# Reordered projection and first-norm work in the edge pass, a shorter softmax carry section, and per-group softmax shares computed inside the aggregation pass

A Trainium2 kernel in raw Bass, reviewed for correctness before it was run.

## The reference

~~~python
import numpy as np
import jax
import jax.numpy as jnp
def _softmax(x, axis=-1):
    return jax.nn.softmax(x, axis=axis)
def _gelu(x):
    return jax.nn.gelu(x, approximate=True)
def _silu(x):
    return jax.nn.silu(x)
def _sigmoid(x):
    return jax.nn.sigmoid(x)
def _layernorm(x, axis=-1, eps=1e-05):
    m = jnp.mean(x, axis=axis, keepdims=True)
    v = jnp.var(x, axis=axis, keepdims=True)
    return (x - m) / jnp.sqrt(v + eps)
def _scatter_add(tgt, idx, src, axis=0):
    return tgt.at[idx].add(src)
def _segment_sum(src, seg, n):
    return jax.ops.segment_sum(src, seg, n)
kernel_name = 'mk_gnn_resnorm_d2_gnn_r32_39ccb6'
def setup_inputs(seed: int=0):
    np.random.seed(seed)
    _w = jnp.asarray
    def _rec_inputs():
        import jax
        import jax.numpy as jnp
        _gk = jax.random.key(seed)
        x = -0.000202 + 1 * jax.random.normal(jax.random.fold_in(_gk, 1), (50000, 128), jnp.float32)
        src = jax.random.randint(jax.random.fold_in(_gk, 2), (25000,), 0, 50000, jnp.int32)
        dst = jnp.minimum((50000 * jax.random.uniform(jax.random.fold_in(_gk, 3), (25000,)) ** 2.0).astype(jnp.int32), 49999)
        _o = jnp.argsort(dst, stable=True)
        src = src[_o]
        dst = dst[_o]
        edge_attr_64 = -9.77346e-05 + 0.999888 * jax.random.normal(jax.random.fold_in(_gk, 11), (25000, 64), jnp.float32)
        return (x, src, dst, edge_attr_64)
    x, src, dst, edge_attr_64 = _rec_inputs()
    def _L0_gnn_setup():
        import jax, jax.numpy as jnp
        import numpy as np
        N = 50000
        NE = 25000
        D = 128
        ED = 64
        H = 8
        HD = D // H
        key = jax.random.key(seed)
        ks = jax.random.split(key, 12)
        g = lambda k, shp: jax.random.normal(k, shp, jnp.float32) * 0.05
        return {'V': jax.random.normal(ks[0], (N, D), jnp.float32), 'E': jax.random.normal(ks[1], (NE, ED), jnp.float32), 'edge_index': jax.random.randint(ks[2], (2, NE), 0, N, jnp.int32), 'Wq': g(ks[3], (D, D)), 'bq': jnp.zeros((D,), jnp.float32), 'Wk': g(ks[4], (D, D)), 'bk': jnp.zeros((D,), jnp.float32), 'Wv': g(ks[5], (D, D)), 'bv': jnp.zeros((D,), jnp.float32), 'Wb': g(ks[6], (ED, 1)), 'bb': jnp.zeros((1,), jnp.float32), 'Wo': g(ks[7], (D, D)), 'bo': jnp.zeros((D,), jnp.float32)}
    _L0_gnn_all = _L0_gnn_setup()
    _L0_gnn_in = {k: v for k, v in _L0_gnn_all.items() if k in ('Wq', 'bq', 'Wk', 'bk', 'Wv', 'bv', 'Wb', 'bb', 'Wo', 'bo')}
    del _L0_gnn_all
    def _L1_gnn_setup():
        import jax, jax.numpy as jnp
        import numpy as np
        N_NODES = 50000
        N_EDGES = 25000
        D_IN = 128
        D_OUT = 128
        ALPHA = 0.2
        key = jax.random.key(seed)
        k1, k2, k3, k4 = jax.random.split(key, 4)
        x = jax.random.normal(k1, (N_NODES, D_IN), dtype=jnp.float32)
        W = jax.random.normal(k2, (D_IN, D_OUT), dtype=jnp.float32) * (1.414 / np.sqrt(D_IN))
        a = jax.random.normal(k3, (2 * D_OUT, 1), dtype=jnp.float32) * 0.1
        edge_index = jax.random.randint(k4, (2, N_EDGES), 0, N_NODES, dtype=jnp.int64)
        return {'x': x, 'W': W, 'a': a, 'edge_index': edge_index}
    _L1_gnn_all = _L1_gnn_setup()
    _L1_gnn_in = {k: v for k, v in _L1_gnn_all.items() if k in ('W', 'a')}
    del _L1_gnn_all
    return {'x': x, 'src': src, 'dst': dst, 'edge_attr_64': edge_attr_64, 'L0_gnn_Wq': _L0_gnn_in['Wq'], 'L0_gnn_bq': _L0_gnn_in['bq'], 'L0_gnn_Wk': _L0_gnn_in['Wk'], 'L0_gnn_bk': _L0_gnn_in['bk'], 'L0_gnn_Wv': _L0_gnn_in['Wv'], 'L0_gnn_bv': _L0_gnn_in['bv'], 'L0_gnn_Wb': _L0_gnn_in['Wb'], 'L0_gnn_bb': _L0_gnn_in['bb'], 'L0_gnn_Wo': _L0_gnn_in['Wo'], 'L0_gnn_bo': _L0_gnn_in['bo'], 'L1_gnn_W': _L1_gnn_in['W'], 'L1_gnn_a': _L1_gnn_in['a']}
def reference(x, src, dst, edge_attr_64, L0_gnn_Wq, L0_gnn_bq, L0_gnn_Wk, L0_gnn_bk, L0_gnn_Wv, L0_gnn_bv, L0_gnn_Wb, L0_gnn_bb, L0_gnn_Wo, L0_gnn_bo, L1_gnn_W, L1_gnn_a):
    import jax
    import jax.numpy as jnp
    def _L0_gnn_ref(V, E, edge_index, Wq, bq, Wk, bk, Wv, bv, Wb, bb, Wo, bo):
        import jax, jax.numpy as jnp
        import numpy as np
        N = 50000
        NE = 25000
        D = 128
        ED = 64
        H = 8
        HD = D // H
        src, dest = (edge_index[0], edge_index[1])
        Q = (V[src] @ Wq + bq).reshape(-1, H, HD)
        K = (V[dest] @ Wk + bk).reshape(-1, H, HD)
        Vv = (V[dest] @ Wv + bv).reshape(-1, H, HD)
        bias = E @ Wb + bb
        scores = jnp.einsum('ehd,ehd->eh', Q, K) / np.float32(np.sqrt(HD)) + bias
        m = jax.ops.segment_max(scores, dest, num_segments=N)
        ex = jnp.exp(scores - m[dest])
        den = jax.ops.segment_sum(ex, dest, num_segments=N)
        alpha = ex / den[dest]
        Hagg = jax.ops.segment_sum(alpha[..., None] * Vv, dest, num_segments=N)
        O = Hagg.reshape(N, H * HD) @ Wo + bo
        return O
    def _L1_gnn_ref(x, W, a, edge_index):
        import jax, jax.numpy as jnp
        import numpy as np
        N_NODES = 50000
        N_EDGES = 25000
        D_IN = 128
        D_OUT = 128
        ALPHA = 0.2
        h = x @ W
        src, dst = (edge_index[0], edge_index[1])
        a1 = a[:D_OUT, 0]
        a2 = a[D_OUT:, 0]
        s1 = h @ a1
        s2 = h @ a2
        e = jax.nn.leaky_relu(s1[src] + s2[dst], negative_slope=ALPHA)
        attention = jax.nn.softmax(e)
        msgs = attention[:, None] * h[src]
        output = jax.ops.segment_sum(msgs, dst, num_segments=N_NODES)
        return output
    edge_index = jnp.stack([src, dst])
    x = _layernorm(x + _L0_gnn_ref(x, edge_attr_64, edge_index, L0_gnn_Wq, L0_gnn_bq, L0_gnn_Wk, L0_gnn_bk, L0_gnn_Wv, L0_gnn_bv, L0_gnn_Wb, L0_gnn_bb, L0_gnn_Wo, L0_gnn_bo), axis=-1)
    x = _layernorm(x + _L1_gnn_ref(x, L1_gnn_W, L1_gnn_a, edge_index), axis=-1)
    return x
_drawn_inputs = setup_inputs
def setup_inputs(seed=0):
    import zlib
    import numpy as np
    out = dict(_drawn_inputs(seed))
    spreads = {'L0_gnn_bq': (0.0, 2.0),
     'L0_gnn_bk': (0.0, 2.0),
     'L0_gnn_bv': (0.0, 0.1),
     'L0_gnn_bo': (0.0, 0.1)}
    factors = {'edge_attr_64': 200.0,
     'L0_gnn_Wq': 200.0,
     'L0_gnn_Wk': 200.0,
     'L0_gnn_Wb': 200.0,
     'L1_gnn_W': 200.0,
     'L1_gnn_a': 200.0}
    for name, (base, spread) in spreads.items():
        noise = np.random.default_rng([zlib.crc32(name.encode()), seed]).standard_normal(out[name].shape)
        drawn = base * np.exp(spread * noise) if base else spread * noise
        out[name] = jnp.asarray(drawn.astype(out[name].dtype))
    for name, factor in factors.items():
        out[name] = (out[name] * factor).astype(out[name].dtype)
    return out
~~~

## The kernel before

This version passed the check below.

Parts that the change does not touch are left out, as marked.

~~~python
import concourse.bass as bass
from concourse import mybir
from contextlib import ExitStack
UNROLL = 4
class Step:
    def __init__(self, off, i=None):
        self.off, self.i = off, i
        self.u, self.w = off % 2, off % 4
        self.g = off if i is None else i * UNROLL + off
    def uses(self, ring):
        count = self.off // ring + 1
        return count if self.i is None else self.i * (UNROLL // ring) + count
    def back(self, k):
        return Step(self.off - k, self.i)
    def runs(self, groups):
        return self.i is not None or 0 <= self.off < groups
def gnn_kernel(nc, x, src, dst, edge_attr, Wq, bq, Wk, bk, Wv, bv, Wb, bb, Wo, bo, W1, a1, out):
    fp32 = mybir.dt.float32
    i32 = mybir.dt.int32
    bf16 = mybir.dt.bfloat16
    ALU = mybir.AluOpType
    ACT = mybir.ActivationFunctionType
    AX = mybir.AxisListType.X
    P = 128
    N, D = x.shape
    NE = src.shape[0]
    ED = edge_attr.shape[1]
    H = 8
    HD = D // H
    G = 4
    TILES = -(-NE // (P * G)) * G
    GROUPS = TILES // G
    EP = P * TILES
    LASTROW = NE - (P - 1) * TILES
    ROWS = (N // P // (GROUPS - 1))
    MAIN = P * ROWS * (GROUPS - 1)
    REST = (N - MAIN) // ROWS
    PEEL = 9
    LOOPS = (GROUPS - PEEL) // UNROLL
    assert (GROUPS - PEEL) % UNROLL == 0 and REST * ROWS == N - MAIN and REST <= P and 0 < LASTROW <= TILES
    GW = G * D
    BW = ROWS * D
    EPS = 1e-5
    BIG = 1e30
    SKIP = 1e5
    SLOPE = 0.2
    CH = H * TILES
    xd_rows = nc.dram_tensor("xd_rows", (EP, D), fp32).ap()
    x1d_rows = nc.dram_tensor("x1d_rows", (EP, D), fp32).ap()
    v_rows = nc.dram_tensor("v_rows", (EP, D), fp32).ap()
    h_rows = nc.dram_tensor("h_rows", (EP, D), fp32).ap()
    x1_table = nc.dram_tensor("x1_table", (N, D), fp32).ap()
    dst_pad = nc.dram_tensor("dst_pad", (EP + 2,), i32)
    def edge_view(a):
        return a.rearrange("(p t) d -> p (t d)", p=P)
    def node_chunk(a, s):
        if s.i is None and s.off == 0:
            return a[MAIN:N, :].rearrange("(p r) d -> p (r d)", r=ROWS)
        return a[0:MAIN, :].rearrange("(p k) d -> p (k d)", p=P)[:, bass.ds((s.g - 1) * BW, BW)]
    def chunk_parts(s):
        return REST if s.i is None and s.off == 0 else P
    with ExitStack() as ctx:
        def sb(name, shape, dt=fp32):
            return ctx.enter_context(nc.sbuf_tensor(name, shape, dt))
        def sem(name):
            return ctx.enter_context(nc.semaphore(name))
        def sems(name, ring):
            return [sem(f"{name}{u}") for u in range(ring)]
        bank = [ctx.enter_context(nc.psum_tensor(f"bank{i}", [P, 512], fp32)) for i in range(8)]
# ... lines 70 to 120 left out
        nstd = sb("nstd", [P, 2, 2, ROWS])
        nsc = sb("nsc", [P, 4, 4, ROWS])
        eps_cols = sb("eps_cols", [P, 2])
        score = sb("score", [P, H, TILES])
        run_max = sb("run_max", [P, H, TILES])
        tmp = sb("tmp", [P, H, TILES])
        weight = sb("weight", [P, H, TILES])
        decay = sb("decay", [P, H, TILES])
        run_sum = sb("run_sum", [P, H, TILES])
        share = sb("share", [P, TILES + G, H])
        ends = sb("ends", [P, 2, H])
        factor_row = sb("factor_row", [H, P])
        carry_row = sb("carry_row", [H, 2, P + 1])
        carry_in = sb("carry_in", [P, H])
        y = sb("y", [P, 2, GW])
        res = sb("res", [P, 4, GW])
        dots = sb("dots", [P, GW])
        dot4 = sb("dot4", [P, 4, G])
        yst = sb("yst", [P, G, 6])
# ... lines 140 to 179 left out
        node_twice, bias_ready = sem("node_twice"), sem("bias_ready")
        bias_chain, node_chain = sem("bias_chain"), sem("node_chain")
        node_loaded = sems("node_loaded", 2)
        node_var, node_std, node_ready, node_applied = (
            sem("node_var"), sem("node_std"), sem("node_ready"), sem("node_applied"))
        x1_stored, out_stored = sems("x1_stored", 2), sems("out_stored", 2)
        soft_chain, ends_ready, ends_T = sem("soft_chain"), sem("ends_ready"), sem("ends_T")
        row_ready, carry_T = sem("row_ready"), sem("carry_T")
        args_ready, exps_done = sem("args_ready"), sem("exps_done")
        share_done = sem("share_done")
        xd_back, v_back = sems("xd_back", 4), sems("v_back", 4)
        hv_done, hv_T, hv_Tsb, o_mm = sem("hv_done"), sem("hv_T"), sem("hv_Tsb"), sem("o_mm")
        c_var, c_std, c_fin_chain, node_fin_chain = sem("c_var"), sem("c_std"), sem("c_fin_chain"), sem("node_fin_chain")
        e_var, e_std, e_fin_chain = sem("e_var"), sem("e_std"), sem("e_fin_chain")
        c_chain, c_stats, c_applied, sd_chain, sd_done = (
            sem("c_chain"), sem("c_stats"), sem("c_applied"), sem("sd_chain"), sem("sd_done"))
        c_y = sem("c_y")
        c_scat, x1d_stored = sems("c_scat", 4), sems("x1d_stored", 4)
        d_idx, d_got, d_chain, d_done = sem("d_idx"), sems("d_got", 4), sem("d_chain"), sem("d_done")
        d_T, d_Tsb, h_mm, h_sb, h_stored = sem("d_T"), sem("d_Tsb"), sem("h_mm"), sem("h_sb"), sems("h_stored", 4)
        att_chain, max_col, max_T, max_one, max_b = (
# ... lines 201 to 211 left out
        def hold(eng, s, value):
            wait(eng, s, value)
            if not isinstance(value, int):
                eng.sem_inc(held_pool if eng is nc.gpsimd else held_dve, 1)
        def pipeline(eng, body, tail=0):
            for g in range(PEEL):
                body(Step(g))
# ... lines 219 to 223 left out
        class Chain:
            def __init__(self, eng, s, per_step, step=None):
                self.eng, self.sem, self.per, self.k = eng, s, per_step, 0
                self.base = 0 if step is None else step.g * per_step
            def put(self, ins):
                self.k += 1
                assert self.per is None or self.k <= self.per
                ins.then_inc(self.sem, 1)
                return self.k
            def see(self, k):
                hold(self.eng, self.sem, self.base + k)
            def link(self, ins):
                self.see(self.put(ins))
        T = lambda a, u, t: a[:, u, t * D:(t + 1) * D]
# ... lines 238 to 241 left out
        def _(sp):
# ... lines 243 to 256 left out
            sp.wait_ge(pad_in, 48)
            sp.dma_start(dst_raw[:, :], bass.AP(dst_pad, 0, [[TILES, P], [1, TILES + 2]])).then_inc(edges_in, 16)
            for tile, w in ((wq, Wq), (wk, Wk), (wv, Wv), (wo, Wo), (w1, W1)):
                sp.dma_start(tile[:, :], w).then_inc(consts_in, 16)
            for c, b in enumerate((bq, bk)):
                sp.dma_start(bcol[:, c:c + 1], b.rearrange("(p a) -> p a", a=1)).then_inc(consts_in, 16)
            sp.dma_start(bb_col[:, :], bb.rearrange("(p a) -> p a", a=1).to_broadcast([P, 1])).then_inc(consts_in, 16)
            sp.dma_start(wb_row[:, :], Wb.rearrange("e a -> a e").to_broadcast([P, ED])).then_inc(consts_in, 16)
            for c, b in enumerate((bv, bo)):
                sp.dma_start(bias_rows[:, c, :], b.rearrange("(a d) -> a d", a=1).to_broadcast([P, D]))\
# ... lines 267 to 275 left out
            def stage2(s):
                if s.runs(GROUPS):
                    wait(sp, node_applied, s.g - 1)
                    sp.dma_start(node_in[0:chunk_parts(s), s.u, :], node_chunk(x, s)).then_inc(node_loaded[s.u], 16)
                b = s.back(1)
# ... lines 281 to 319 left out
            def stage7(s):
                wait(sp, xa_done, s.g - 3)
                sp.dma_start(h_in[:, s.w, :], edge_view(h_rows)[:, bass.ds(s.g * GW, GW)]).then_inc(h_back[s.w], 16)
                wait(sp, e_y, s.g - 3)
                sp.dma_start(xd[:, s.w, :], edge_view(x1d_rows)[:, bass.ds(s.g * GW, GW)]).then_inc(x1d_back[s.w], 16)
            pipeline(sp, stage7)
            all_done(sp, out_stored, 1)
# ... lines 327 to 329 left out
        def _(pool):
# ... lines 331 to 340 left out
            pool.affine_select(out=head_sel[:, :], in_=head_sel[:, :], compare_op=ALU.is_ge, fill=0.0,
                               base=0, pattern=[[-HD, H]], channel_multiplier=1).then_inc(built, 1)
            pool.wait_ge(built, 3)
            pool.affine_select(out=head_sel[:, :], in_=head_sel[:, :], compare_op=ALU.is_ge, fill=0.0,
                               base=HD - 1, pattern=[[HD, H]], channel_multiplier=-1).then_inc(built, 1)
            def rows(tile, u, t):
                return tile[:, u, t * D:(t + 1) * D]
            def gather(tile, table, idx, u, t, done):
# ... lines 349 to 364 left out
            all_done(pool, x1_stored, 1)
            def stage4(s):
                hold(pool, c_applied, s.g + 1)
                for t in range(G):
# ... lines 369 to 392 left out
        def _(pe):
# ... lines 394 to 398 left out
            pe.wait_ge(prep, 1)
            for c in range(2):
                last = mm(bank[1][:, c * D:(c + 1) * D], a_wide[:, c, :], w1T[:, :], start=True, stop=True)
            last.then_inc(v_done, 1)
            def add_bias(to, k):
                mm(to[:, :], ones_bf[:, :], bias_parts[:, k, :].unsqueeze(1).to_broadcast([96, G, D]),
                   start=True, stop=False)
            def stage2(s):
                d, b = s.back(2), s.back(1)
                if d.runs(GROUPS):
                    wait(pe, prod_done, d.g + 1)
                    wait(pe, score_done, d.g - 1)
                    for t in range(G):
                        last = mm(bank[6 + d.u][:, t * H:(t + 1) * H], prodT[:, d.u, t * P:(t + 1) * P],
                                  head_sel[:, :], start=True, stop=True)
                    last.then_inc(s_done, 1)
                if b.runs(GROUPS):
                    wait(pe, xT_sb, b.g * 2 + 2)
                    wait(pe, q_sb, b.g)
                    wait(pe, prod_done, b.g)
                    mm(bank[4][:, :], wq[:, :], xsT[:, b.u, :], start=True, stop=True)
                    mm(bank[5][:, :], wk[:, :], xdT[:, b.u, :], start=True, stop=True).then_inc(qk_done, 1)
                    wait(pe, v_sb, b.g - 1)
                    add_bias(bank[b.u], 0)
                    for t in range(G):
                        last = mm(bank[b.u][:, t * D:(t + 1) * D], T(xdT, b.u, t), wv[:, :], start=False,
                                  stop=t == G - 1)
                    last.then_inc(v_mm, 1)
                if s.runs(GROUPS):
                    wait(pe, xT_sb, s.g * 2)
                    wait(pe, got_src[s.w], s.uses(4) * 16 * G)
                    for t in range(G):
                        tr(bank[2][:, t * P:(t + 1) * P], T(xs, s.w, t), ident[:, :])
                    wait(pe, got_dst[s.w], s.uses(4) * 16 * G)
                    for t in range(G):
                        last = tr(bank[3][:, t * P:(t + 1) * P], T(xd, s.w, t), ident[:, :])
                    last.then_inc(xT_done, 1)
            pe.wait_ge(prep, 2)
            pipeline(pe, stage2, 2)
            pe.wait_ge(v_sb, GROUPS)
            for k in range(2):
                pe.wait_ge(ends_ready, k + 1)
# ... lines 441 to 443 left out
                tr(bank[1][:, 0:H], carry_row[:, k, 0:P], ident[0:H, 0:H]).then_inc(carry_T, 1)
            def stage4(s):
                b = s.back(1)
                if b.runs(GROUPS):
# ... lines 448 to 451 left out
                        last = mm(bank[b.u][:, t * D:(t + 1) * D], T(hT, b.u, t), wo[:, :], start=False,
                                  stop=t == G - 1)
                    last.then_inc(o_mm, 1)
                if s.runs(GROUPS):
                    wait(pe, hv_done, s.g + 1)
                    wait(pe, hv_Tsb, s.g - 1)
                    for t in range(G):
                        last = tr(bank[2 + s.u][:, t * P:(t + 1) * P], T(hv, s.u, t), ident[:, :])
                    last.then_inc(hv_T, 1)
            pe.wait_ge(share_done, 1)
            pipeline(pe, stage4, 1)
            def stage5(s):
                b = s.back(1)
                if b.runs(GROUPS):
                    wait(pe, d_Tsb, b.g + 1)
                    wait(pe, h_sb, b.g - 1)
                    for t in range(G):
                        last = mm(bank[4 + b.u][:, t * D:(t + 1) * D], T(xsT, b.u, t), w1[:, :], start=True, stop=True)
                    last.then_inc(h_mm, 1)
                if s.runs(GROUPS):
                    wait(pe, d_got[s.w], s.uses(4) * 16 * G)
                    wait(pe, d_Tsb, s.g - 1)
                    for t in range(G):
# ... lines 475 to 479 left out
            pe.wait_ge(max_one, 1)
            mm(bank[3][:, 0:1], ones[0:1, :], max_all[:, :], start=True, stop=True).then_inc(max_b, 1)
            pe.wait_ge(exp_done, 1)
            mm(bank[4][:, 0:1], ones[:, :], exp_sum[:, :], start=True, stop=True)
            mm(bank[5][:, 0:P], ones[:, :], diag[:, :], start=True, stop=True).then_inc(sum_b, 1)
            pe.wait_ge(att_ready, 1)
            def stage7(s):
                wait(pe, x1d_back[s.w], s.uses(4) * 16)
                wait(pe, e_applied, s.g - 3)
                mm(bank[s.w][:, :], ident[:, :], xd[:, s.w, :], start=True, stop=False)
                wait(pe, r_chain, (s.g + 1) * G)
                mm(bank[s.w][:, :], ident[:, :], agg[:, s.u, :], start=False, stop=True).then_inc(e_y, 1)
            pipeline(pe, stage7)
            tr(bank[4][:, 0:P], T(agg, (GROUPS - 1) % 2, G - 1), ident[:, :]).then_inc(f_pe, 1)
# ... lines 494 to 496 left out
        def _(act):
            fn = nc.scalar.activation
            act.wait_ge(w1T_done, 1)
            fn(w1T[:, :], bank[0][:, 0:P], ACT.Copy).then_inc(w1T_sb, 1)
            def stage2(s):
                b = s.back(1)
                if b.runs(GROUPS):
                    n = chunk_parts(b)
                    wait(act, node_var, b.g + 1)
                    wait(act, node_ready, b.g - 1)
                    var = nmv[0:n, b.u, :, 1]
                    fn(nstd[0:n, b.u, 0, :], var, ACT.Sqrt, bias=eps_cols[0:n, 0:1])
                    fn(nstd[0:n, b.u, 1, :], var, ACT.Sqrt, bias=eps_cols[0:n, 1:2], scale=1.0 + EPS)\
                        .then_inc(node_std, 1)
                if b.runs(GROUPS):
                    wait(act, qk_done, b.g + 1)
                    wait(act, prod_done, b.g)
                    fn(qT[:, :], bank[4][:, :], ACT.Identity, bias=bcol[:, 0:1]).then_inc(q_sb, 1)
                    wait(act, node_ready, b.g + 1)
                    wait(act, x1_stored[b.u], b.back(2).uses(2) * 16)
                    wait(act, node_twice, b.g - 1)
                    for r in range(ROWS):
                        cols = slice(r * D, (r + 1) * D)
                        last = fn(node_x1[0:n, b.u, cols], node_in[0:n, b.u, cols], ACT.Identity,
                                  bias=nsc[0:n, b.w, 2, r:r + 1], scale=nsc[0:n, b.w, 0, r:r + 1])
                    last.then_inc(node_applied, 1)
                    wait(act, v_mm, b.g + 1)
                    wait(act, v_stored[b.u], b.back(2).uses(2) * 16)
                    fn(v_out[:, b.u, :], bank[b.u][:, :], ACT.Copy).then_inc(v_sb, 1)
                if s.runs(GROUPS):
                    wait(act, xT_done, s.g + 1)
                    wait(act, v_mm, s.g - 1)
                    fn(xsT[:, s.u, :], bank[2][:, :], ACT.Copy).then_inc(xT_sb, 1)
                    fn(xdT[:, s.u, :], bank[3][:, :], ACT.Copy).then_inc(xT_sb, 1)
            act.wait_ge(consts_in, 16 * 13)
            pipeline(act, stage2, 1)
            for k in range(3):
                act.wait_ge(args_ready, k + 1)
                e = (weight, decay, tmp)[k]
                fn(e[:, :, :], e[:, :, :], ACT.Exp).then_inc(exps_done, 1)
            act.wait_ge(share_done, 1)
            def apply(b, rows, stats, done, at, first_free):
                wait(act, stats, b.g + 1)
                first_free()
                fn(idx_slot[:, b.w, 0:G], at[:, bass.ds(b.g * G, G)], ACT.Copy)
                for t in range(G):
                    last = fn(T(res, b.w, t), rows[:, t * D:(t + 1) * D], ACT.Identity,
                              bias=ysc[:, b.u, 1, t:t + 1], scale=ysc[:, b.u, 0, t:t + 1])
                last.then_inc(done, 1)
            def deviation(b, var_ready, std_ready, stats):
                wait(act, var_ready, b.g + 1)
                wait(act, stats, b.g - 1)
                fn(ystd[:, b.u, :], ymv[:, b.u, :, 1], ACT.Sqrt, bias=eps_cols[:, 0:1]).then_inc(std_ready, 1)
            def stage4(s):
                b, a = s.back(3), s.back(1)
                if b.runs(GROUPS):
                    deviation(b, c_var, c_std, c_stats)
                if a.runs(GROUPS):
                    wait(act, hv_T, a.g + 1)
                    wait(act, o_mm, a.g - 1)
                    fn(hT[:, a.u, :], bank[2 + a.u][:, :], ACT.Copy).then_inc(hv_Tsb, 1)
                if b.runs(GROUPS):
                    def free():
                        wait(act, sd_done, b.g - 3)
                        wait(act, x1d_stored[b.w], b.back(4).uses(4) * 16)
                        wait(act, c_scat[b.w], b.back(4).uses(4) * 16 * G)
                    apply(b, y[:, b.u, :], c_stats, c_applied, at_last, free)
            pipeline(act, stage4, 3)
            def stage5(s):
                b = s.back(1)
                if s.runs(GROUPS):
                    wait(act, d_T, s.g + 1)
                    wait(act, h_mm, s.g - 1)
                    fn(xsT[:, s.u, :], bank[6 + s.u][:, :], ACT.Copy).then_inc(d_Tsb, 1)
                if b.runs(GROUPS):
                    wait(act, h_mm, b.g + 1)
                    wait(act, h_stored[b.w], b.back(4).uses(4) * 16)
                    fn(h_out[:, b.w, :], bank[4 + b.u][:, :], ACT.Copy).then_inc(h_sb, 1)
            pipeline(act, stage5, 1)
            act.wait_ge(neg_ready, 1)
            fn(att[:, :], logit[:, :], ACT.Exp, bias=neg_max[:, :], accum_out=exp_sum[:, :]).then_inc(exp_done, 1)
            act.wait_ge(att_ready, 1)
            all_done(act, x1d_stored, 1)
            all_done(act, c_scat, G)
            def stage7(s):
                b = s.back(3)
                if s.runs(GROUPS):
                    wait(act, h_back[s.w], s.uses(4) * 16)
                    wait(act, r_chain, (s.g - 1) * G)
                    for t in range(G):
                        last = fn(T(xa, s.u, t), T(h_in, s.w, t), ACT.Copy, scale=att[:, bass.ds(s.g * G + t, 1)])
                    last.then_inc(xa_done, 1)
                if b.runs(GROUPS):
                    deviation(b, e_var, e_std, e_stats)
                    apply(b, bank[b.w], e_stats, e_applied, at_last2,
                          lambda: wait(act, e_scat[b.w], b.back(4).uses(4) * 16 * G))
            pipeline(act, stage7, 3)
            act.wait_ge(f_dve, 3)
            fn(ystd[:, 0, 0:1], ymv[:, 0, 0, 1:2], ACT.Sqrt, bias=eps_cols[:, 0:1]).then_inc(f_act, 1)
            act.wait_ge(f_dve, 4)
            fn(total[:, :], y[:, 0, 0:D], ACT.Identity, bias=ysc[:, 0, 1, 0:1], scale=ysc[:, 0, 0, 0:1])\
                .then_inc(f_act, 1)
        @block.vector
        def _(dve):
            v = nc.vector
            chain = Chain(dve, prep_chain, None)
            v.memset(ones[:, :], 1.0)
            v.memset(eps_cols[:, 0:1], EPS)
            v.memset(eps_cols[:, 1:2], EPS * EPS)
            v.memset(dst_tab[:, TILES:], 0)
            v.memset(part[:, :], 0.0)
            v.memset(carryT[:, 0:1], 0.0)
            v.memset(carry_row[:, 0, 0:1], -BIG)
            v.memset(decay[:, :, 0:1], -BIG)
            v.memset(share[:, TILES:, :], 0.0)
            v.memset(carry_row[:, 1, 0:1], 0.0)
            dve.wait_ge(consts_in, 16 * 13)
            for c in range(2):
                last = v.tensor_copy(a_wide[:, c, :], a_col[:, c:c + 1].to_broadcast([P, P]))
            last.then_inc(prep, 1)
            v.memset(bias_parts[:, :, :], 0.0)
            v.memset(ones_bf[:, :], 1.0)
            chain.link(v.tensor_copy(bias_high[:, :, :], bias_rows[:, :, :]))
            v.tensor_copy(bias_parts[0:1, :, :], bias_high[0:1, :, :])
# ... lines 621 to 655 left out
            v.tensor_copy(v_src[:, :], bank[1][:, 0:D])
            v.tensor_copy(v_dst[:, :], bank[1][:, D:2 * D]).then_inc(prep, 1)
            def fetch_indices(s, both, ready):
                at = bass.ds((s.g + 2) * G, G)
                w = (s.w + 2) % 4
                last = v.tensor_copy(idx_slot[:, w, 0:G], src_tab[:, at])
                if both:
                    last = v.tensor_copy(idx_slot[:, w, G:2 * G], dst_tab[:, at])
                last.then_inc(ready, 1)
            def stage2(s):
                b, d = s.back(1), s.back(2)
                if b.runs(GROUPS):
                    nb = chunk_parts(b)
                    fin = Chain(dve, node_fin_chain, 1, b)
                    k = nsc[0:nb, b.w, :, :]
                    wait(dve, node_std, b.g + 1)
                    wait(dve, node_twice, b.g - 3)
                    inverse = fin.put(v.reciprocal(k[:, 0:2], nstd[0:nb, b.u, :, :]))
                    fin.see(inverse)
                    v.tensor_tensor(k[:, 3], nstd[0:nb, b.u, 0, :], k[:, 1], ALU.mult)
                    v.scalar_tensor_tensor(k[:, 2], nmv[0:nb, b.u, :, 0], -1.0, k[:, 0], ALU.mult, ALU.mult)\
                        .then_inc(node_ready, 1)
                if s.runs(GROUPS):
                    wait(dve, got_src[d.w], d.uses(4) * 16 * G)
                    wait(dve, got_dst[d.w], d.uses(4) * 16 * G)
                    fetch_indices(s, True, idx_ready)
                    n = chunk_parts(s)
# ... lines 683 to 686 left out
                    product = ec.put(v.tensor_tensor(mul, edge_in[:, cols].rearrange("p (t e) -> p t e", t=G),
                                                     wb_row[:, :].unsqueeze(1).to_broadcast([P, G, ED]), ALU.mult))
                    wait(dve, node_loaded[s.u], s.uses(2) * 16)
                    biased = c.put(v.tensor_tensor(yv, yv, bo_row[0:n, :].unsqueeze(1).to_broadcast([n, ROWS, D]),
                                                   ALU.add))
# ... lines 692 to 697 left out
                if b.runs(GROUPS):
                    wait(dve, q_sb, b.g + 1)
                    wait(dve, s_done, b.g - 1)
                    v.scalar_tensor_tensor(prodT[:, b.u, :], bank[5][:, :], bcol[:, 1:2], qT[:, :],
                                           ALU.add, ALU.mult).then_inc(prod_done, 1)
                if s.runs(GROUPS):
                    ec.see(total_e)
                    v.tensor_scalar(edge_bias[:, s.w, 1, :], edge_bias[:, s.w, 0, :], bb_col[:, :], None, ALU.add)\
                        .then_inc(bias_ready, 1)
                if d.runs(GROUPS):
                    wait(dve, s_done, d.g + 1)
                    wait(dve, bias_ready, d.g + 1)
                    v.scalar_tensor_tensor(score[:, :, bass.ds(d.g * G, G)],
                                           bank[6 + d.u][:, 0:G * H].rearrange("p (t h) -> p h t", t=G),
                                           float(HD) ** -0.5,
                                           edge_bias[:, d.w, 1, :].unsqueeze(1).to_broadcast([P, H, G]),
                                           ALU.mult, ALU.add).then_inc(score_done, 1)
                if s.runs(GROUPS):
                    c.see(stats)
                    for r in range(ROWS):
                        last = v.bn_aggr(nmv[0:n, s.u, r, :], nst[0:n, r, :])
                    last.then_inc(node_var, 1)
                if d.runs(GROUPS):
                    nd = chunk_parts(d)
                    rows = lambda a: a[0:nd, d.u, :].rearrange("p (r d) -> p r d", r=ROWS)
                    wait(dve, node_applied, d.g + 1)
                    wait(dve, out_stored[d.u], d.back(2).uses(2) * 16)
                    v.tensor_tensor(rows(node_out), rows(node_x1),
                                    nsc[0:nd, d.w, 3, :].unsqueeze(2).to_broadcast([nd, ROWS, D]), ALU.mult)\
                        .then_inc(node_twice, 1)
            fetch_indices(Step(-2), True, idx_ready)
            fetch_indices(Step(-1), True, idx_ready)
            dve.wait_ge(attr_in, 48)
            pipeline(dve, stage2, 2)
            flat = lambda a: a[:, :, :].rearrange("p h t -> p (h t)")
            along = lambda a: a.unsqueeze(1).to_broadcast([P, H, TILES])
            over = lambda a: a.unsqueeze(2).to_broadcast([P, H, TILES])
            c = Chain(dve, soft_chain, None)
            dve.wait_ge(score_done, GROUPS)
            c.link(v.tensor_tensor_scan(flat(run_max), flat(pen_local), flat(score), -BIG, ALU.add, ALU.max))
            v.tensor_copy(ends[:, 0, :], run_max[:, :, TILES - 1]).then_inc(ends_ready, 1)
            dve.wait_ge(ends_T, 1)
            c.link(v.tensor_copy(factor_row[:, :], bank[0][0:H, P:2 * P]))
            v.tensor_tensor_scan(carry_row[:, 0, 1:P + 1], factor_row[:, :], bank[0][0:H, 0:P], -BIG,
                                 ALU.add, ALU.max).then_inc(row_ready, 1)
            dve.wait_ge(carry_T, 1)
            c.link(v.tensor_copy(carry_in[:, :], bank[1][:, 0:H]))
            c.link(v.tensor_tensor(tmp[:, :, :], along(pen_first[:, :]), over(carry_in[:, :]), ALU.add))
            c.link(v.tensor_tensor(run_max[:, :, :], run_max[:, :, :], tmp[:, :, :], ALU.max))
            v.tensor_tensor(weight[:, :, :], score[:, :, :], run_max[:, :, :], ALU.subtract).then_inc(args_ready, 1)
            c.link(v.tensor_tensor(decay[:, :, 1:TILES], run_max[:, :, 0:TILES - 1], run_max[:, :, 1:TILES],
                                   ALU.subtract))
            v.tensor_tensor(decay[:, :, 1:TILES], decay[:, :, 1:TILES], pen_local[:, :, 1:TILES], ALU.add)\
                .then_inc(args_ready, 1)
            v.tensor_tensor(tmp[:, :, :], tmp[:, :, :], run_max[:, :, :], ALU.subtract).then_inc(args_ready, 1)
            dve.wait_ge(exps_done, 3)
            c.link(v.tensor_tensor_scan(flat(run_sum), flat(decay), flat(weight), 0.0, ALU.mult, ALU.add))
            v.tensor_copy(ends[:, 1, :], tmp[:, :, TILES - 1])
            v.tensor_copy(ends[:, 0, :], run_sum[:, :, TILES - 1]).then_inc(ends_ready, 1)
            dve.wait_ge(ends_T, 2)
            c.link(v.tensor_copy(factor_row[:, :], bank[0][0:H, P:2 * P]))
            v.tensor_tensor_scan(carry_row[:, 1, 1:P + 1], factor_row[:, :], bank[0][0:H, 0:P], 0.0,
                                 ALU.mult, ALU.add).then_inc(row_ready, 1)
            dve.wait_ge(carry_T, 2)
            c.link(v.tensor_copy(carry_in[:, :], bank[1][:, 0:H]))
            c.link(v.tensor_tensor(tmp[:, :, :], tmp[:, :, :], over(carry_in[:, :]), ALU.mult))
            c.link(v.tensor_tensor(run_sum[:, :, :], run_sum[:, :, :], tmp[:, :, :], ALU.add))
            c.link(v.reciprocal(decay[:, :, :], run_sum[:, :, :]))
            v.tensor_tensor(share[:, 0:TILES, :].rearrange("p t h -> p h t"), run_sum[:, :, :], decay[:, :, :],
                            ALU.mult)\
                .then_inc(share_done, 1)
            def invert(b, chain_sem, std_ready, applied):
                c = Chain(dve, chain_sem, 1, b)
                wait(dve, std_ready, b.g + 1)
                wait(dve, applied, b.g - 1)
                c.put(v.reciprocal(ysc[:, b.u, 0, :], ystd[:, b.u, :]))
                return c
            def shift(b, c, stats_done):
                c.see(1)
                v.scalar_tensor_tensor(ysc[:, b.u, 1, :], ymv[:, b.u, :, 0], -1.0, ysc[:, b.u, 0, :],
                                       ALU.mult, ALU.mult).then_inc(stats_done, 1)
            def moments(b, rows, tiles):
                for t in tiles:
                    last = v.bn_stats(yst[:, t, :], rows[:, t * D:(t + 1) * D])
                return last
            def combine(b, tiles):
                for t in tiles:
                    last = v.bn_aggr(ymv[:, b.u, t, :], yst[:, t, :])
                return last
            def dot(rows, vector, b, dot_sem):
                for t in range(G):
                    last = v.tensor_tensor_reduce(out=dots[:, t * D:(t + 1) * D], in0=T(rows, b.w, t), in1=vector[:, :],
                                                  scale=1.0, scalar=0.0, op0=ALU.mult, op1=ALU.add,
                                                  accum_out=dot4[:, b.w, t:t + 1])
                last.then_inc(dot_sem, 1)
            def keep_dots(scores, b, dot_sem, done):
                wait(dve, dot_sem, b.g + 1)
                v.tensor_copy(scores[:, bass.ds(b.g * G, G)], dot4[:, b.w, :]).then_inc(done, 1)
            def stage4(s):
                b, i, d = s.back(2), s.back(3), s.back(4)
                if s.runs(GROUPS):
                    wait(dve, v_back[s.w], s.uses(4) * 16)
                    wait(dve, hv_T, s.g - 1)
                    v.tensor_tensor(hv[:, s.u, :].rearrange("p (q c) -> p q c", c=HD),
                                    v_in[:, s.w, :].rearrange("p (q c) -> p q c", c=HD),
                                    share[:, bass.ds(s.g * G, G), :].rearrange("p t h -> p (t h)").unsqueeze(2)
                                    .to_broadcast([P, G * H, HD]), ALU.mult).then_inc(hv_done, 1)
                if i.runs(GROUPS):
                    inverse = invert(i, c_fin_chain, c_std, c_applied)
                if b.runs(GROUPS):
                    wait(dve, o_mm, b.g + 1)
                    wait(dve, xd_back[b.w], b.uses(4) * 16)
                    wait(dve, c_applied, b.g - 1)
                    v.tensor_tensor(y[:, b.u, :], xd[:, b.w, :], bank[b.u][:, :], ALU.add).then_inc(c_y, 1)
                if i.runs(GROUPS):
                    shift(i, inverse, c_stats)
# ... lines 814 to 817 left out
                if b.runs(GROUPS):
                    c = Chain(dve, c_chain, 1, b)
                    wait(dve, c_y, b.g + 1)
                    stats = c.put(moments(b, y[:, b.u, :], range(G)))
                if d.runs(GROUPS):
                    keep_dots(s_dst, d, sd_chain, sd_done)
                if b.runs(GROUPS):
                    c.see(stats)
                    combine(b, range(G)).then_inc(c_var, 1)
            dve.wait_ge(share_done, 1)
            all_done(dve, v_stored, 1)
            pipeline(dve, stage4, 4)
            all_done(dve, c_scat, G)
            fetch_indices(Step(-2), False, d_idx)
            fetch_indices(Step(-1), False, d_idx)
            def stage5(s):
                wait(dve, d_got[s.w], s.uses(4) * 16 * G)
                fetch_indices(s, False, d_idx)
                wait(dve, d_chain, s.g)
                dot(xs, v_src, s, d_chain)
                keep_dots(s_src, s, d_chain, d_done)
# ... lines 839 to 844 left out
            c.link(v.tensor_tensor(logit[:, :], logit2[:, :], pen_pad[:, :], ALU.add))
            v.tensor_reduce(max_p[:, :], logit[:, :], AX, ALU.max).then_inc(max_col, 1)
            dve.wait_ge(max_T, 1)
            v.tensor_reduce(max_all[:, :], bank[2][0:1, 0:P], AX, ALU.max).then_inc(max_one, 1)
            dve.wait_ge(max_b, 1)
            v.tensor_scalar(neg_max[:, :], bank[3][:, 0:1], -1.0, None, ALU.mult).then_inc(neg_ready, 1)
            dve.wait_ge(sum_b, 1)
            v.tensor_copy(chunkrow[:, :], bank[5][:, 0:P])
            c.link(v.reciprocal(inv_sum[:, :], bank[4][:, 0:1]))
            v.tensor_scalar(att[:, :], att[:, :], inv_sum[:, :], None, ALU.mult).then_inc(att_ready, 1)
            def stage7(s):
                a, b, i = s.back(1), s.back(2), s.back(3)
# ... lines 857 to 905 left out
            dve.wait_ge(f_pe, 2)
            v.tensor_tensor(total[:, :], part[:, :], bank[5][:, 0:P], ALU.add).then_inc(f_dve, 1)
            dve.wait_ge(f_dve, 2)
            dve.wait_ge(f_got, 16)
# ... lines 910 to 917 left out
_INS = ["x", "src", "dst", "edge_attr_64", "L0_gnn_Wq", "L0_gnn_bq", "L0_gnn_Wk", "L0_gnn_bk", "L0_gnn_Wv",
        "L0_gnn_bv", "L0_gnn_Wb", "L0_gnn_bb", "L0_gnn_Wo", "L0_gnn_bo", "L1_gnn_W", "L1_gnn_a"]
def kernel(**inputs):
# ... lines 921 to 926 left out
    for name in _INS:
        a = np.ascontiguousarray(inputs[name])
        arrays[f"in_{name}"] = a
        args.append(nc.dram_tensor(f"in_{name}", a.shape, mb.dt.from_np(a.dtype), kind="ExternalInput").ap())
    args.append(nc.dram_tensor("out_dram", inputs["x"].shape, mb.dt.float32, kind="ExternalOutput").ap())
# ... lines 932 to 934 left out
~~~

## The change

The change shortens the stalls between engines in the first graph layer. In the edge pass, the query/key matmuls move to the head of their PE step, the query copy moves one step earlier, the node normalisation on ScalarE is split around it, and the last second-norm product moves into a wait of the softmax section. The softmax carry is folded in with one fused instruction per head. The division that gives the shares is no longer done for all tiles at once: each aggregation step computes its own group's shares into a two-slot ring one step ahead of their use. A dummy Sqrt loads the activation table early.

~~~diff
--- before.py
+++ after.py
@@ -126,9 +126,10 @@
         tmp = sb("tmp", [P, H, TILES])
         weight = sb("weight", [P, H, TILES])
         decay = sb("decay", [P, H, TILES])
         run_sum = sb("run_sum", [P, H, TILES])
-        share = sb("share", [P, TILES + G, H])
+        share = sb("share", [P, 2, 2, G * H])
+        table_cell = sb("table_cell", [P, 1])
         ends = sb("ends", [P, 2, H])
         factor_row = sb("factor_row", [H, P])
         carry_row = sb("carry_row", [H, 2, P + 1])
         carry_in = sb("carry_in", [P, H])
@@ -185,10 +186,11 @@
         x1_stored, out_stored = sems("x1_stored", 2), sems("out_stored", 2)
         soft_chain, ends_ready, ends_T = sem("soft_chain"), sem("ends_ready"), sem("ends_T")
         row_ready, carry_T = sem("row_ready"), sem("carry_T")
         args_ready, exps_done = sem("args_ready"), sem("exps_done")
-        share_done = sem("share_done")
+        sums_done = sem("sums_done")
         xd_back, v_back = sems("xd_back", 4), sems("v_back", 4)
+        share_chain, share_ready = sem("share_chain"), sem("share_ready")
         hv_done, hv_T, hv_Tsb, o_mm = sem("hv_done"), sem("hv_T"), sem("hv_Tsb"), sem("o_mm")
         c_var, c_std, c_fin_chain, node_fin_chain = sem("c_var"), sem("c_std"), sem("c_fin_chain"), sem("node_fin_chain")
         e_var, e_std, e_fin_chain = sem("e_var"), sem("e_std"), sem("e_fin_chain")
         c_chain, c_stats, c_applied, sd_chain, sd_done = (
@@ -404,21 +406,22 @@
                 mm(to[:, :], ones_bf[:, :], bias_parts[:, k, :].unsqueeze(1).to_broadcast([96, G, D]),
                    start=True, stop=False)
             def stage2(s):
                 d, b = s.back(2), s.back(1)
+                if b.runs(GROUPS):
+                    wait(pe, xT_sb, b.g * 2 + 2)
+                    wait(pe, q_sb, b.g)
+                    wait(pe, prod_done, b.g)
+                    mm(bank[4][:, :], wq[:, :], xsT[:, b.u, :], start=True, stop=True)
+                    mm(bank[5][:, :], wk[:, :], xdT[:, b.u, :], start=True, stop=True).then_inc(qk_done, 1)
                 if d.runs(GROUPS):
                     wait(pe, prod_done, d.g + 1)
                     wait(pe, score_done, d.g - 1)
                     for t in range(G):
                         last = mm(bank[6 + d.u][:, t * H:(t + 1) * H], prodT[:, d.u, t * P:(t + 1) * P],
                                   head_sel[:, :], start=True, stop=True)
                     last.then_inc(s_done, 1)
                 if b.runs(GROUPS):
-                    wait(pe, xT_sb, b.g * 2 + 2)
-                    wait(pe, q_sb, b.g)
-                    wait(pe, prod_done, b.g)
-                    mm(bank[4][:, :], wq[:, :], xsT[:, b.u, :], start=True, stop=True)
-                    mm(bank[5][:, :], wk[:, :], xdT[:, b.u, :], start=True, stop=True).then_inc(qk_done, 1)
                     wait(pe, v_sb, b.g - 1)
                     add_bias(bank[b.u], 0)
                     for t in range(G):
                         last = mm(bank[b.u][:, t * D:(t + 1) * D], T(xdT, b.u, t), wv[:, :], start=False,
@@ -457,9 +460,9 @@
                     wait(pe, hv_Tsb, s.g - 1)
                     for t in range(G):
                         last = tr(bank[2 + s.u][:, t * P:(t + 1) * P], T(hv, s.u, t), ident[:, :])
                     last.then_inc(hv_T, 1)
-            pe.wait_ge(share_done, 1)
+            pe.wait_ge(sums_done, 1)
             pipeline(pe, stage4, 1)
             def stage5(s):
                 b = s.back(1)
                 if b.runs(GROUPS):
@@ -507,35 +510,41 @@
                     var = nmv[0:n, b.u, :, 1]
                     fn(nstd[0:n, b.u, 0, :], var, ACT.Sqrt, bias=eps_cols[0:n, 0:1])
                     fn(nstd[0:n, b.u, 1, :], var, ACT.Sqrt, bias=eps_cols[0:n, 1:2], scale=1.0 + EPS)\
                         .then_inc(node_std, 1)
-                if b.runs(GROUPS):
-                    wait(act, qk_done, b.g + 1)
-                    wait(act, prod_done, b.g)
-                    fn(qT[:, :], bank[4][:, :], ACT.Identity, bias=bcol[:, 0:1]).then_inc(q_sb, 1)
-                    wait(act, node_ready, b.g + 1)
-                    wait(act, x1_stored[b.u], b.back(2).uses(2) * 16)
-                    wait(act, node_twice, b.g - 1)
-                    for r in range(ROWS):
-                        cols = slice(r * D, (r + 1) * D)
-                        last = fn(node_x1[0:n, b.u, cols], node_in[0:n, b.u, cols], ACT.Identity,
-                                  bias=nsc[0:n, b.w, 2, r:r + 1], scale=nsc[0:n, b.w, 0, r:r + 1])
-                    last.then_inc(node_applied, 1)
-                    wait(act, v_mm, b.g + 1)
-                    wait(act, v_stored[b.u], b.back(2).uses(2) * 16)
-                    fn(v_out[:, b.u, :], bank[b.u][:, :], ACT.Copy).then_inc(v_sb, 1)
                 if s.runs(GROUPS):
                     wait(act, xT_done, s.g + 1)
                     wait(act, v_mm, s.g - 1)
                     fn(xsT[:, s.u, :], bank[2][:, :], ACT.Copy).then_inc(xT_sb, 1)
                     fn(xdT[:, s.u, :], bank[3][:, :], ACT.Copy).then_inc(xT_sb, 1)
+                def first_norm(rows):
+                    for r in rows:
+                        cols = slice(r * D, (r + 1) * D)
+                        last = fn(node_x1[0:n, b.u, cols], node_in[0:n, b.u, cols], ACT.Identity,
+                                  bias=nsc[0:n, b.w, 2, r:r + 1], scale=nsc[0:n, b.w, 0, r:r + 1])
+                    return last
+                if b.runs(GROUPS):
+                    wait(act, node_ready, b.g + 1)
+                    wait(act, x1_stored[b.u], b.back(2).uses(2) * 16)
+                    wait(act, node_twice, b.g - 1)
+                    first_norm(range(ROWS // 2))
+                    wait(act, v_mm, b.g + 1)
+                    wait(act, v_stored[b.u], b.back(2).uses(2) * 16)
+                    fn(v_out[:, b.u, :], bank[b.u][:, :], ACT.Copy).then_inc(v_sb, 1)
+                if s.runs(GROUPS):
+                    wait(act, qk_done, s.g + 1)
+                    wait(act, prod_done, s.g)
+                    fn(qT[:, :], bank[4][:, :], ACT.Identity, bias=bcol[:, 0:1]).then_inc(q_sb, 1)
+                if b.runs(GROUPS):
+                    first_norm(range(ROWS // 2, ROWS)).then_inc(node_applied, 1)
             act.wait_ge(consts_in, 16 * 13)
             pipeline(act, stage2, 1)
             for k in range(3):
                 act.wait_ge(args_ready, k + 1)
                 e = (weight, decay, tmp)[k]
                 fn(e[:, :, :], e[:, :, :], ACT.Exp).then_inc(exps_done, 1)
-            act.wait_ge(share_done, 1)
+            fn(table_cell[:, :], eps_cols[:, 0:1], ACT.Sqrt)
+            act.wait_ge(sums_done, 1)
             def apply(b, rows, stats, done, at, first_free):
                 wait(act, stats, b.g + 1)
                 first_free()
                 fn(idx_slot[:, b.w, 0:G], at[:, bass.ds(b.g * G, G)], ACT.Copy)
@@ -607,9 +616,8 @@
             v.memset(part[:, :], 0.0)
             v.memset(carryT[:, 0:1], 0.0)
             v.memset(carry_row[:, 0, 0:1], -BIG)
             v.memset(decay[:, :, 0:1], -BIG)
-            v.memset(share[:, TILES:, :], 0.0)
             v.memset(carry_row[:, 1, 0:1], 0.0)
             dve.wait_ge(consts_in, 16 * 13)
             for c in range(2):
                 last = v.tensor_copy(a_wide[:, c, :], a_col[:, c:c + 1].to_broadcast([P, P]))
@@ -661,8 +669,16 @@
                 last = v.tensor_copy(idx_slot[:, w, 0:G], src_tab[:, at])
                 if both:
                     last = v.tensor_copy(idx_slot[:, w, G:2 * G], dst_tab[:, at])
                 last.then_inc(ready, 1)
+            def second_norm(d):
+                nd = chunk_parts(d)
+                rows = lambda a: a[0:nd, d.u, :].rearrange("p (r d) -> p r d", r=ROWS)
+                wait(dve, node_applied, d.g + 1)
+                wait(dve, out_stored[d.u], d.back(2).uses(2) * 16)
+                v.tensor_tensor(rows(node_out), rows(node_x1),
+                                nsc[0:nd, d.w, 3, :].unsqueeze(2).to_broadcast([nd, ROWS, D]), ALU.mult)\
+                    .then_inc(node_twice, 1)
             def stage2(s):
                 b, d = s.back(1), s.back(2)
                 if b.runs(GROUPS):
                     nb = chunk_parts(b)
@@ -716,57 +732,53 @@
                     c.see(stats)
                     for r in range(ROWS):
                         last = v.bn_aggr(nmv[0:n, s.u, r, :], nst[0:n, r, :])
                     last.then_inc(node_var, 1)
-                if d.runs(GROUPS):
-                    nd = chunk_parts(d)
-                    rows = lambda a: a[0:nd, d.u, :].rearrange("p (r d) -> p r d", r=ROWS)
-                    wait(dve, node_applied, d.g + 1)
-                    wait(dve, out_stored[d.u], d.back(2).uses(2) * 16)
-                    v.tensor_tensor(rows(node_out), rows(node_x1),
-                                    nsc[0:nd, d.w, 3, :].unsqueeze(2).to_broadcast([nd, ROWS, D]), ALU.mult)\
-                        .then_inc(node_twice, 1)
+                if d.runs(GROUPS) and (s.i is not None or s.g < GROUPS + 1):
+                    second_norm(d)
             fetch_indices(Step(-2), True, idx_ready)
             fetch_indices(Step(-1), True, idx_ready)
             dve.wait_ge(attr_in, 48)
             pipeline(dve, stage2, 2)
             flat = lambda a: a[:, :, :].rearrange("p h t -> p (h t)")
-            along = lambda a: a.unsqueeze(1).to_broadcast([P, H, TILES])
-            over = lambda a: a.unsqueeze(2).to_broadcast([P, H, TILES])
             c = Chain(dve, soft_chain, None)
             dve.wait_ge(score_done, GROUPS)
             c.link(v.tensor_tensor_scan(flat(run_max), flat(pen_local), flat(score), -BIG, ALU.add, ALU.max))
             v.tensor_copy(ends[:, 0, :], run_max[:, :, TILES - 1]).then_inc(ends_ready, 1)
+            second_norm(Step(GROUPS - 1))
             dve.wait_ge(ends_T, 1)
             c.link(v.tensor_copy(factor_row[:, :], bank[0][0:H, P:2 * P]))
             v.tensor_tensor_scan(carry_row[:, 0, 1:P + 1], factor_row[:, :], bank[0][0:H, 0:P], -BIG,
                                  ALU.add, ALU.max).then_inc(row_ready, 1)
             dve.wait_ge(carry_T, 1)
             c.link(v.tensor_copy(carry_in[:, :], bank[1][:, 0:H]))
-            c.link(v.tensor_tensor(tmp[:, :, :], along(pen_first[:, :]), over(carry_in[:, :]), ALU.add))
-            c.link(v.tensor_tensor(run_max[:, :, :], run_max[:, :, :], tmp[:, :, :], ALU.max))
+            c.put(v.tensor_tensor(tmp[:, :, :], pen_first[:, :].unsqueeze(1).to_broadcast([P, H, TILES]),
+                                  carry_in[:, :].unsqueeze(2).to_broadcast([P, H, TILES]), ALU.add))
+            for h in range(H):
+                last = v.scalar_tensor_tensor(run_max[:, h, :], pen_first[:, :], carry_in[:, h:h + 1], run_max[:, h, :],
+                                              ALU.add, ALU.max)
+            c.link(last)
             v.tensor_tensor(weight[:, :, :], score[:, :, :], run_max[:, :, :], ALU.subtract).then_inc(args_ready, 1)
             c.link(v.tensor_tensor(decay[:, :, 1:TILES], run_max[:, :, 0:TILES - 1], run_max[:, :, 1:TILES],
                                    ALU.subtract))
             v.tensor_tensor(decay[:, :, 1:TILES], decay[:, :, 1:TILES], pen_local[:, :, 1:TILES], ALU.add)\
                 .then_inc(args_ready, 1)
             v.tensor_tensor(tmp[:, :, :], tmp[:, :, :], run_max[:, :, :], ALU.subtract).then_inc(args_ready, 1)
+            dve.wait_ge(exps_done, 2)
+            c.link(v.tensor_tensor_scan(flat(run_sum), flat(decay), flat(weight), 0.0, ALU.mult, ALU.add))
             dve.wait_ge(exps_done, 3)
-            c.link(v.tensor_tensor_scan(flat(run_sum), flat(decay), flat(weight), 0.0, ALU.mult, ALU.add))
             v.tensor_copy(ends[:, 1, :], tmp[:, :, TILES - 1])
             v.tensor_copy(ends[:, 0, :], run_sum[:, :, TILES - 1]).then_inc(ends_ready, 1)
             dve.wait_ge(ends_T, 2)
             c.link(v.tensor_copy(factor_row[:, :], bank[0][0:H, P:2 * P]))
             v.tensor_tensor_scan(carry_row[:, 1, 1:P + 1], factor_row[:, :], bank[0][0:H, 0:P], 0.0,
                                  ALU.mult, ALU.add).then_inc(row_ready, 1)
             dve.wait_ge(carry_T, 2)
             c.link(v.tensor_copy(carry_in[:, :], bank[1][:, 0:H]))
-            c.link(v.tensor_tensor(tmp[:, :, :], tmp[:, :, :], over(carry_in[:, :]), ALU.mult))
-            c.link(v.tensor_tensor(run_sum[:, :, :], run_sum[:, :, :], tmp[:, :, :], ALU.add))
-            c.link(v.reciprocal(decay[:, :, :], run_sum[:, :, :]))
-            v.tensor_tensor(share[:, 0:TILES, :].rearrange("p t h -> p h t"), run_sum[:, :, :], decay[:, :, :],
-                            ALU.mult)\
-                .then_inc(share_done, 1)
+            for h in range(H):
+                last = v.scalar_tensor_tensor(run_sum[:, h, :], tmp[:, h, :], carry_in[:, h:h + 1], run_sum[:, h, :],
+                                              ALU.mult, ALU.add)
+            last.then_inc(sums_done, 1)
             def invert(b, chain_sem, std_ready, applied):
                 c = Chain(dve, chain_sem, 1, b)
                 wait(dve, std_ready, b.g + 1)
                 wait(dve, applied, b.g - 1)
@@ -793,16 +805,25 @@
             def keep_dots(scores, b, dot_sem, done):
                 wait(dve, dot_sem, b.g + 1)
                 v.tensor_copy(scores[:, bass.ds(b.g * G, G)], dot4[:, b.w, :]).then_inc(done, 1)
             def stage4(s):
-                b, i, d = s.back(2), s.back(3), s.back(4)
-                if s.runs(GROUPS):
-                    wait(dve, v_back[s.w], s.uses(4) * 16)
-                    wait(dve, hv_T, s.g - 1)
-                    v.tensor_tensor(hv[:, s.u, :].rearrange("p (q c) -> p q c", c=HD),
-                                    v_in[:, s.w, :].rearrange("p (q c) -> p q c", c=HD),
-                                    share[:, bass.ds(s.g * G, G), :].rearrange("p t h -> p (t h)").unsqueeze(2)
-                                    .to_broadcast([P, G * H, HD]), ALU.mult).then_inc(hv_done, 1)
+                a, b, i, d = s.back(1), s.back(3), s.back(4), s.back(5)
+                if s.runs(GROUPS):
+                    sums = run_sum[:, :, bass.ds(s.g * G, G)]
+                    part_of = lambda k: share[:, s.u, k, :].rearrange("p (t h) -> p h t", t=G)
+                    sc = Chain(dve, share_chain, 1, s)
+                    inverse_sum = sc.put(v.reciprocal(part_of(0), sums))
+                if a.runs(GROUPS):
+                    wait(dve, v_back[a.w], a.uses(4) * 16)
+                    wait(dve, hv_T, a.g - 1)
+                    wait(dve, share_ready, a.g + 1)
+                    v.tensor_tensor(hv[:, a.u, :].rearrange("p (q c) -> p q c", c=HD),
+                                    v_in[:, a.w, :].rearrange("p (q c) -> p q c", c=HD),
+                                    share[:, a.u, 1, :].unsqueeze(2).to_broadcast([P, G * H, HD]), ALU.mult)\
+                        .then_inc(hv_done, 1)
+                if s.runs(GROUPS):
+                    sc.see(inverse_sum)
+                    v.tensor_tensor(part_of(1), sums, part_of(0), ALU.mult).then_inc(share_ready, 1)
                 if i.runs(GROUPS):
                     inverse = invert(i, c_fin_chain, c_std, c_applied)
                 if b.runs(GROUPS):
                     wait(dve, o_mm, b.g + 1)
@@ -823,11 +844,11 @@
                     keep_dots(s_dst, d, sd_chain, sd_done)
                 if b.runs(GROUPS):
                     c.see(stats)
                     combine(b, range(G)).then_inc(c_var, 1)
-            dve.wait_ge(share_done, 1)
+            dve.wait_ge(sums_done, 1)
             all_done(dve, v_stored, 1)
-            pipeline(dve, stage4, 4)
+            pipeline(dve, stage4, 5)
             all_done(dve, c_scat, G)
             fetch_indices(Step(-2), False, d_idx)
             fetch_indices(Step(-1), False, d_idx)
             def stage5(s):
~~~

## The check

The check is the build for the chip, then a run in the instruction-level simulator with its race detector on. The run must end, and the outputs must be finite and agree with the reference within bounds. The ways it can end:

A. it passes
B. a data race: two accesses to the same memory (SBUF, PSUM or DRAM) that nothing orders, a PSUM bank conflict among them
C. a semaphore race: a wait that different increments can meet, or an increment or clear that is not ordered with a wait and can change what the wait sees
D. deadlock or hang: instructions wait on each other for ever, whether the build finds the cycle, the simulator stops, or the run times out
E. NaN or inf turns up in an output or on the way
F. wrong values: finite, but they differ from the reference by more than the check allows
G. a read of memory that was never written or still holds another tile's data, or an access out of bounds
H. the build refuses the kernel: no space, an operand or instruction that the hardware rules do not allow, or a check of the builder such as low-precision accumulation
I. the chip stops the program with an error

## The review, before the run

Sizes: TILES = 196, GROUPS = 49, ROWS = 8, PEEL = 9, and 10 loop trips of 4 steps.

**Stage 2, deadlock (highest risk).** ScalarE at step s now waits `qk_done >= s.g + 1`, which PE raises at step s+1.
- That PE block comes first in its step. It needs `xT_sb >= 2s+2` (ScalarE step s, earlier in the step), `q_sb >= s` (ScalarE step s-1) and `prod_done >= s` (VectorE step s).
- VectorE's product at step s needs `q_sb >= s`, `node_std >= s` (top of ScalarE step s) and `node_loaded` for group s.
- SP loads group s after `node_applied >= s-1`, raised at the end of ScalarE step s-1.
- ScalarE's v copy at step s needs nothing of PE beyond step s.
- Every edge points backwards, and steps 0 and 1 also work out. At step 49 ScalarE runs only the `b` parts, and PE's tail step 49 supplies `qk_done = 49`.

**Stage 2, buffers.**
- `bank[4]`, `bank[5]`: the PE block keeps its waits on `q_sb` and `prod_done`.
- `qT`: rewritten after `wait(act, prod_done, s.g)`, so group s-1's product has read it.
- `xsT`, `xdT`: still guarded by `v_mm >= s.g - 1`. The q/k matmuls still precede the v matmuls on PE.
- `bank[6 + d.u]` and `prodT`: `score_done` and `s_done` waits unchanged.
- `node_x1`: both halves are written after the `x1_stored` and `node_twice` waits. `node_applied` rises only with the second half.
- `node_in`: reloaded only after both halves have been read.

**Last second norm.** The tail skips `s.g = 50`, and `second_norm(Step(GROUPS - 1))` runs once. Step(48) equals Step(50).back(2), so `u`, `w` and the `out_stored` value (24*16) match. `node_twice` still reaches 49, and nothing VectorE waits for before that call depends on it.

**Softmax section.**
- `(pen_first + carry) max run_max` is the old arithmetic.
- `tmp` is only `put`, but `c.link(last)` waits for the later count before `tmp` is read. The increment on the last of the eight instructions covers the earlier seven, the pattern `moments` already relies on.
- `exps_done >= 2` covers `weight` and `decay`; `tmp` is read only after 3.
- `sums_done` follows the last reads of `bank[0]` and `bank[1]`, so PE may reuse them.

**Stage 4.** With `a = s.back(1)`, the old offsets 0, 2, 3, 4 become 1, 3, 4, 5. The old VectorE work keeps its relative order, so waits against PE, ScalarE and SP behave as before. Tail 5 ends with `d` = 48 at step 53. In the loop `off - 5 >= 4`.

**The share ring deserves the least trust.** The Trainium skill's VectorE perf modes page says program order does not make a same-engine read-after-write safe, so each read of a just-written share needs a wait or an explicit drain; each rewrite is traced to a wait as well.
- Reciprocal to multiply: `sc.see(inverse_sum)`, base `s.g`, one increment per step.
- Multiply to `hv`: `wait(dve, share_ready, a.g + 1)`.
- Slot 0 rewritten at s+2: step s+1 has already waited for `share_ready >= s+1`, so its reader is finished.
- Slot 1 rewritten at s+2: its reader is `hv` at step s+1. The rewrite waits for `share_chain >= s+3`, raised by the reciprocal issued after that `hv`.

**Shapes and layout.** The share is written as `(t h)` and read flat as q = t*8 + h, matching `v_in` with c = 16. `run_sum[:, :, ds(s.g*G, G)]` ends at 196 for group 48, in bounds without the old padding. Nothing rewrites `run_sum` in the shown code.

**Build and reads.** `share` shrinks from 6400 to 512 bytes per partition. There are two more semaphores on net. `first_norm` sees `n` set wherever it is called. `table_cell` reads the initialised `eps_cols` and is never read itself. The removed `along` and `over` have no remaining use in the shown lines. A use of them or of `share_done` in an omitted line would fail the build, which is unlikely.

**Numerics.** Same reciprocal and product on the same sums, so NaN exposure is unchanged.

Chances: A 87%, B 4%, C 1%, D 3%, E 0.5%, F 1.5%, G 1%, H 2%, I 0%.

Forecast: A.

## The result

The version passed the check.

## Why

The version passed. No single line decides it; four reordered places had to keep their ordering, and in the printed code they do. Sizes: TILES 196, GROUPS 49, ROWS 8.

**The earlier query copy.** In ScalarE's `stage2`, the copies ending in `.then_inc(xT_sb, 1)` now stand above `wait(act, qk_done, s.g + 1)`. On PE, `wait(pe, xT_sb, b.g * 2 + 2)` stands above the matmul that raises `qk_done`. For group s, PE therefore needs two increments that ScalarE has already issued earlier in its own step s. PE's other needs, `q_sb >= s` and `prod_done >= s`, come from ScalarE step s-1 and VectorE step s. In the printed lines VectorE's product in step s needs `q_sb >= s`, the `node_std` from the top of ScalarE's step s, the load of group s that SP issues after `node_applied >= s-1`, and older work.

Had the `qT` block stood above the xT copies, ScalarE would wait for `qk_done` in front of the copies, and PE would wait for those copies in front of its matmul: a hang (not run).

**The split first norm.** `node_applied` is raised only by `first_norm(range(ROWS // 2, ROWS))`. SP reloads `node_in`, and `second_norm` reads `node_x1`, only after that count. Raising it on the first half would leave the reads of rows 4 to 7 of `node_in` with no printed wait before SP's reload, and the last group's rows 4 to 7 of `node_x1` with none before `second_norm`; for earlier groups VectorE's next `node_std` wait, on a later ScalarE increment, would still cover them (not run).

**The softmax carry.** `carry_in` is still written through `c.link`, so its wait stands before the eight fused instructions that take `carry_in[:, h:h + 1]` as a scalar. The Trainium skill's page "VectorE: DVE Perf Modes" reports such a scalar read stale on the chip when the producer is the preceding instruction and no semaphore stands between. `c.link(last)` waits for a count that includes the `tmp` write's own increment; the seven other heads carry none and rest on VectorE finishing its instructions in issue order. The scan now starts at `exps_done` 2, which matches the order `(weight, decay, tmp)`; `tmp` is read only after 3.

**The share ring.** Two waits hold it, in four roles.
- `sc.see(inverse_sum)` stands between the reciprocal and the product that reads it.
- `wait(dve, share_ready, a.g + 1)` stands before `hv` reads the product, and it also proves that half 0 of that slot has been read before step s+2 writes it again.
- Half 1, read by `hv` in step s+1, is rewritten in step s+2 only after `share_chain >= s+3`. The reciprocal that raises this count was issued after that `hv`.

With one slot instead of `s.u`, the reciprocal of step s+1 would overwrite half 0 before the wait on `share_ready`, and the product would follow `hv` with no wait covering it (not run).

**Counts.** The old offsets 2, 3, 4 became 3, 4, 5, and the tail went from 4 to 5, so group 48's `keep_dots` falls in step 53 and is built. The skipped norm at step 50 is made up by `second_norm(Step(GROUPS - 1))`, so `node_twice` still reaches 49.

**Not settled.** Only the whole version was run. SP's parts, `pipeline` and `wait` are partly left out, so their loop offsets are inferred from the classes and the pass. The run does not show whether any part saves time.

## On a chip

A simulator pass does not show the time saved; the early `table_cell` Sqrt aims at a table switch that the Trainium skill's page "ScalarE: Activation LUTs" puts at about 2.7 µs. The ring and the fused carry also rest, in the code, on a later VectorE increment proving that earlier VectorE instructions have finished, and nothing shown runs this kernel on a chip.

## The review in hindsight

The forecast was right. Two steps decided it: the stage 2 trace, which listed what PE's moved block needs and found none that depends on anything ScalarE issues after its own wait on `qk_done`, and the share ring, where each reuse of half 0 and half 1 was tied to a semaphore value.

One sentence is loose. "Every edge points backwards" does not describe the new `qk_done` wait: ScalarE in step s waits for PE's step s+1. The review had said so itself at the head of the same section. What makes this safe is the order within ScalarE's step, with the xT copies above the wait, and the review records that only as "earlier in the step". The conclusion stands.

The worry about leftover uses of `along`, `over` or `share_done` in lines left out was kept at a small chance, and the pass closes it.

## What to carry to other kernels

When a wait is moved earlier so that one engine waits for another engine's next step, list what that next step needs and check that whatever the waiter itself must raise stands above its own wait in code order, and that what other engines must raise does not in turn depend on anything the waiter issues below that wait. When a whole-array result becomes a small ring on one engine, find for each slot the wait between the write and its reader, since program order alone does not make a read after a write safe on VectorE, and the wait that covers its last reader before the rewrite. When a stage is shifted by one step, check that the tail grew by one and that the final counts still reach the number of groups.
